# A change to a kernel

A Trainium2 kernel in raw Bass. Each change is traced through the code before it is run; then its result is given, and at the end why.

## The inputs

From the reference program:

~~~python
kernel_name = 'mk_flamingo_gated_d2_seqx_r4_e5d1b3'
~~~

The reference program's inputs, by name, type and shape:

~~~text
x: float32 [8, 100, 256]
ctx_768: float32 [8, 361, 192]
g_xattn: float32 [2]
g_ffn: float32 [2]
L0_xattn_Wq: float32 [256, 256]
L0_xattn_bq: float32 [256]
L0_xattn_Wk: float32 [192, 256]
L0_xattn_bk: float32 [256]
L0_xattn_Wv: float32 [192, 256]
L0_xattn_bv: float32 [256]
L0_xattn_W1: float32 [256, 512]
L0_xattn_b1: float32 [512]
L0_xattn_W2: float32 [512, 256]
L0_xattn_b2: float32 [256]
L0_ffn_w_router: float32 [256, 8]
L0_ffn_w1: float32 [8, 256, 1024]
L0_ffn_b1: float32 [8, 1024]
L0_ffn_w2: float32 [8, 1024, 256]
L0_ffn_b2: float32 [8, 256]
L1_xattn_W_d2v: float32 [256, 192]
L1_xattn_b_d2v: float32 [256]
L1_xattn_W_img: float32 [256, 256]
L1_xattn_b_img: float32 [256]
L1_xattn_W_txt: float32 [256, 256]
L1_xattn_b_txt: float32 [256]
L1_xattn_W_att0: float32 [128, 256]
L1_xattn_b_att0: float32 [128]
L1_xattn_W_att1: float32 [128, 256]
L1_xattn_b_att1: float32 [128]
L1_xattn_W_f1: float32 [1024, 512]
L1_xattn_b_f1: float32 [1024]
L1_xattn_W_f2: float32 [256, 1024]
L1_xattn_b_f2: float32 [256]
L1_ffn_sim_matrix: float32 [256, 16]
L1_ffn_gates: float32 [16]
L1_ffn_q_proj: float32 [16, 256, 128]
L1_ffn_k_proj: float32 [16, 256, 128]
L1_ffn_v_proj: float32 [16, 256, 128]
L1_ffn_o_proj: float32 [16, 128, 256]
~~~

## The kernel

This version passes the check below. Parts that the changes do not touch are left out, as marked.

~~~python
from contextlib import ExitStack
import concourse.bass as bass
import numpy as np
from concourse import mybir
ALU = mybir.AluOpType
ACT = mybir.ActivationFunctionType
AX = mybir.AxisListType
F32 = mybir.dt.float32
BF16 = mybir.dt.bfloat16
I32 = mybir.dt.int32
U32 = mybir.dt.uint32
RMAX = bass.bass_isa.ReduceOp.max
RADD = bass.bass_isa.ReduceOp.add
P = 128
B, N, D = 8, 100, 256
T = B * N
HT = T // 2
M, DT = 361, 192
KC = DT // 2
H, HD = 16, 16
CH = [(0, 121), (121, 121), (242, 119)]
CW = 121
F0 = 512
E0, FE = 8, 1024
KF = FE // P
# ... lines 26 to 31 stand in the diff
VW = HD + 1
EXTRA = [[(0, j) for j in range(0, 6)], [(0, j) for j in range(6, 12)], [(0, j) for j in range(12, 16)], [], [],
# ... lines 34 to 36 left out
EPS = 1e-5
BIG = 1e30
# ... lines 39 to 45 stand in the diff
COLS = {"bq": 0, "bk": 2, "b1": 4, "d2v": 8, "img": 10, "att": 12, "txt": 14, "f1": 16, "bv": 24}
COLS_W = 28
ROWS = {"bv": (0, 256), "b2": (256, 512), "att": (512, 768), "f2": (768, 1024),
        "gates": (1024, 1040), "gx": (1040, 1042), "gf": (1042, 1044)}
ROWS_W = 1044
TERN = {}
# ... lines 52 to 57 left out
TERN_NAMES = list(TERN)
# ... lines 59 to 66 left out
UNIT, CHAIN = {}, {}
# ... lines 68 to 76 left out
def shape_constants():
    c = np.zeros((P, CONST_W), np.float32)
    def put(name, value):
        a, b = CONST[name]
        c[:, a:b][:value.shape[0]] = value
    i = np.arange(P)
    put("ident", np.eye(P, dtype=np.float32))
    put("ones", np.ones((P, P), np.float32))
    put("before", (i[:N, None] < i[None, :N]).astype(np.float32))
    put("quadmask", (i[:, None] % 64 // HD == i[None, :4]).astype(np.float32))
    put("rowmask", np.stack([i % 64 < 3, (i % 64 >= 32) & (i % 64 < 35)], 1).astype(np.float32))
# ... lines 88 to 94 stand in the diff
    return c
def flamingo(nc, d):
    ctx = ExitStack()
    with ctx:
        def sb(name, shape, dt=F32):
            return ctx.enter_context(nc.sbuf_tensor(name, shape, dt))
# ... lines 101 to 103 left out
        cols = sb("cols", [P, COLS_W])
        rows = sb("rows", [P, ROWS_W])
        tern = sb("tern", [P, TERN_W], BF16)
        x = sb("x", [N, B, D])
        xn_region = sb("xn", [P, B * D])
        xn = xn_region[0:N, :].rearrange("p (b d) -> p b d", b=B)
        xT = sb("xT", [P, 2, T])
        ws = sb("ws", [P, 2, 7])
        wabs = sb("wabs", [P, 14])
        scol = sb("scol", [P, 64])
        kvT = sb("kvT", [P, 2, B, M])
        kvt_region = sb("kvt", [P, 3 * B * 2 * P])
        kvt = kvt_region[0:CW, :].rearrange("p (c b a n) -> p c b a n", c=3, b=B, a=2)
        avg = sb("avg", [P, 2, B])
# ... lines 118 to 124 stand in the diff
        psum = [banks[:, i, :] for i in range(8)]
        def const(name, n=P):
            a, b = CONST[name]
            return consts[0:n, a:b]
        ident = const("ident")
        def raw(name):
            p, w, _ = TERN[name]
            home = stage if name == "f1" else region
            return home[0:p, RAW[name]:RAW[name] + w]
        def weight(name):
            p, w, at = TERN[name]
            return tern[0:p, at:at + w]
        ctx_a = region[:, 0:5776].rearrange("p (k b m) -> p k b m", k=2, b=B)
        qc = stage[:, 4096:6984].bitcast(BF16).rearrange("p (k b m) -> p k b m", k=2, b=B)
# ... lines 139 to 165 left out
        e_b1 = [cut(KF) for _ in range(2)]
        e_b2 = [cut(D) for _ in range(2)]
        xs = [cut(D) for _ in range(2)]
        xsT = [cut(D).rearrange("p (k s) -> p k s", k=2) for _ in range(2)]
        hsT = [cut(KF * SLOTS).rearrange("p (m s) -> p m s", m=KF) for _ in range(2)]
        ys = [cut(D) for _ in range(2)]
        y_tok = cut(B * D)[0:N].rearrange("p (b n) -> p b n", b=B)
# ... lines 173 to 177 left out
        bprobsT = [cut(3 * N)[0:CW] for _ in range(2)]
# ... lines 179 to 212 left out
        tmp256 = sb("tmp256", [N, 2, D])
        small = sb("small", [N, 6, B, E1])
        lg, l_a, l_b, l_c, l_d, l_c2 = (small[:, n] for n in range(6))
        nm3 = small[:, 0:4].rearrange("p n b e -> p (n b e)").bitcast(BF16)\
            .rearrange("p (u w i z) -> p u w i z", u=2, w=4, i=4)
# ... lines 218 to 228 stand in the diff
        top_w = sb("top_w", [N, B])
        umax = sb("umax", [P, 16])
        sim = sb("sim", [P, 2, E1])
        simsq = sb("simsq", [P, 2, E1])
# ... lines 233 to 248 stand in the diff
            "sq_done", "simsq_done", "simn_mm", "lg_mm", "lg_act", "lg_vec", "w_done", "wT_mm", "wT_out",
# ... lines 250 to 255 left out
        block = ctx.enter_context(nc.Block())
# ... lines 257 to 263 stand in the diff
            sp.dma_start(cols[:, 0:24], d["cols"]).then_inc(S["w_kv_in"], 16)
            sp.dma_start(w_a[0:KC, 512:1536], d["w_a"][0:KC, 512:1536]).then_inc(S["w_kv_in"], 16)
            for part, (b0, b1) in enumerate(CTX_PARTS):
                sp.dma_start(ctx_a[0:KC, :, b0:b1], d["ctxT"][:, :, b0:b1]).then_inc(S[f"ctx_in{part}"], 16)
                if part == 1:
                    sp.dma_start(consts[:, :], d["consts"]).then_inc(S["consts_in"], 16)
                if part == 2:
                    sp.dma_start(w_a[:, 0:512], d["w_a"][:, 0:512]).then_inc(S["w_q_in"], 16)
            sp.dma_start(raw("f2"), d["t_f2"]).then_inc(S["f2_in"], 16)
# ... lines 273 to 285 left out
            def load_expert_2(u, e):
                sp.dma_start(e_w2[u], d["e_w2"][e]).then_inc(S[f"w2_in{u}"], 16)
            def load_bias(u, e):
                sp.dma_start(e_b1[u], d["e_b1"][e]).then_inc(S[f"w2_in{u}"], 16)
                sp.dma_start(e_b2[u], d["e_b2"][bass.ds(e, 1), :].to_broadcast([P, D])).then_inc(S[f"w2_in{u}"], 16)
            sp.wait_ge(S["quantised"], 3)
            for u in range(2):
                load_expert(u, u)
            sp.wait_ge(S["x1_done"], B)
# ... lines 295 to 300 stand in the diff
                sp.wait_ge(S["y_mm"], t - 1)
                load_expert_2(u, e)
                sp.wait_ge(S["y_out"], t + 1)
                load_bias(u, e)
            with sp.Fori(1, E0 // 2) as i:
                for u in range(2):
                    reload(u, i * 2 + u, i * 2 + u)
            sp.wait_ge(S["te_done"], 1)
            with sp.Fori(0, OVER // 2) as i:
# ... lines 310 to 315 stand in the diff
                sp.dma_start(p_w[u], d["p_qkv"][e]).then_inc(S[f"p_in{u}"], 16)
# ... lines 317 to 348 left out
        def _(pool):
# ... lines 350 to 380 left out
            pool.partition_all_reduce(wabs[:, 12:14], wabs[:, 5:7], P, RADD).then_inc(S["w_abs_all"], 1)
# ... lines 382 to 385 left out
            for b in range(6, B):
# ... lines 387 to 416 stand in the diff
        @block.vector
        def _(dve):
            steps = [0]
            def link(ins):
                steps[0] += 1
                ins.then_inc(S["dve_step"], 1)
                dve.wait_ge(S["dve_step"], steps[0])
            def token_stats(b):
                return dve.bn_stats(stats[:, b, :], x[:, b, :])
            def layernorm(k, last_stats):
# ... lines 427 to 433 left out
                for b in range(B):
                    dve.tensor_scalar(xn[:, b, :], x[:, b, :], mv[:, b, 0:1], rstd[:, b:b + 1],
                                      ALU.subtract, ALU.mult).then_inc(S["ln_out"], 1)
            def scale_of(n, col, w):
                dve.wait_ge(S["max_all"], n)
                link(dve.tensor_scalar(scol[:, col + 2:col + 3], scol[:, col + 1:col + 2], 1e-8, 1.0 / 127.0,
                                       ALU.max, ALU.mult))
                link(dve.reciprocal(scol[:, col + 3:col + 4], scol[:, col + 2:col + 3]))
                a = TERN_NAMES.index(w[0])
                link(dve.tensor_scalar(scol[:, 40 + a:40 + a + len(w)], ws[:, 0, a:a + len(w)],
                                       scol[:, col + 2:col + 3], None, ALU.mult))
# ... lines 445 to 451 stand in the diff
            dve.memset(small[:, 0:4], 0.0)
            dve.memset(v_all[:, :, :, :, HD:VW].rearrange("p r c h w -> p (r c h) w"), 1.0).then_inc(S["v_ones"], 1)
            link(dve.memset(scol[:, :], 0.0))
            def ctx_maximum(part):
                b0, b1 = CTX_PARTS[part]
                dve.wait_ge(S[f"ctx_in{part}"], 16)
# ... lines 458 to 467 left out
            dve.tensor_reduce(scol[0:KC, 0:1], umax[0:KC, 0:5], AX.X, ALU.max).then_inc(S["max_part"], 1)
# ... lines 469 to 474 left out
            def thresholds(a, b):
                for i, name in list(enumerate(TERN_NAMES))[a:b]:
                    p, w, _ = TERN[name]
# ... lines 478 to 489 left out
            def ternarise(*names):
                for name in names:
                    i, p = TERN_NAMES.index(name), TERN[name][0]
                    link(dve.tensor_scalar(weight(name), raw(name), ws[0:p, 1, i:i + 1], None,
                                           ALU.is_lt))
                    above(name)
# ... lines 496 to 507 left out
                dve.tensor_reduce(scol[:, col:col + 1], umax[:, :], AX.X, ALU.max).then_inc(S["max_part"], 1)
            def score_maxima(b, w):
                for h in range(2):
                    dve.wait_ge(S["x_mm"], 2 * (4 * b + w) + h + 1)
                    at_h = 4 * (w % 2) + 2 * h + w // 2
# ... lines 513 to 525 left out
            def normalise(b):
# ... lines 527 to 529 left out
                dve.tensor_tensor(tmp256[:, 0, :].rearrange("p (h w) -> p h w", h=H), sums[:, :, 0:HD],
                                  recip[:, :, None].to_broadcast([N, H, HD]), ALU.mult).then_inc(S["on_done"], 1)
# ... lines 532 to 535 left out
            quantise(qc[0:KC], ctx_a[0:KC], kvT[0:KC, :, :, :], 0, KC).then_inc(S["quantised"], 1)
# ... lines 537 to 542 stand in the diff
                        score_maxima(n + 1, w)
# ... lines 544 to 547 left out
                            chain_scale(0, 4)
# ... lines 549 to 554 stand in the diff
                    normalise(n - 1)
                if n == 3:
                    scale_of(2, 4, ("img",))
                    quantise(qc[:, :, 0:4], ctx_a[:, :, 0:4], ctx_a[:, :, 0:4], 4)
                if n == 4:
                    quantise(qc[:, :, 4:8], ctx_a[:, :, 4:8], ctx_a[:, :, 4:8], 4).then_inc(S["quantised"], 1)
            chain_scale(1, 8)
# ... lines 562 to 567 stand in the diff
                    dve.wait_ge(S["y0_mm"], b + 1)
                    link(dve.tensor_tensor(tmp256[:, b % 2, :], psum[b % 4][0:N, 0:D], rows[0:N, 256:512],
                                           ALU.add))
                    dve.scalar_tensor_tensor(x[:, b, :], tmp256[:, b % 2, :], tg[0:N, 0:1], x[:, b, :],
                                             ALU.mult, ALU.add).then_inc(S["x1_done"], 1)
# ... lines 573 to 577 left out
            lg8, a8, b8 = lg[:, :, 0:E0], l_a[:, :, 0:E0], l_b[:, :, 0:E0]
            def over_e(t, n=E0):
                return t[:, :, None].to_broadcast([N, B, n])
            def along_b(row, n=E0):
                return row[:, None, :].to_broadcast([N, B, n])
            link(dve.tensor_copy(lg8, psum[0][0:N, 0:B * E0].rearrange("p (b e) -> p b e", b=B)))
            link(dve.tensor_reduce(r_a[:, :], lg8, AX.X, ALU.max))
            dve.tensor_tensor(a8, lg8, over_e(r_a), ALU.subtract).then_inc(S["logit_a"], 1)
# ... lines 586 to 638 stand in the diff
                    dve.wait_ge(S[f"w2_in{u}"], i * 48 + 48)
                    for m in range(4, 8):
                        dve.tensor_scalar(hsT[u][:, m, :], psum[2 * u + 1][:, (m - 4) * P:(m - 3) * P],
                                          e_b1[u][:, m:m + 1], 0.0, ALU.add, ALU.max).then_inc(S["h_out_v"], 1)
                    dve.wait_ge(S["y_mm"], i * 2 + (u + 1))
                    dve.wait_ge(S[f"y_stored{u}"], i * 16 + 16)
# ... lines 645 to 651 stand in the diff
                    dve.wait_ge(S["x2_done"], b)
                    ins = token_stats(b - 1)
            layernorm(3, ins)
            dve.wait_ge(S["xT_ready"], 12)
            dve.tensor_reduce(scol[:, 12:13], xT[:, :, :], AX.XY, ALU.max, apply_absolute_value=True)\
                .then_inc(S["max_part"], 1)
# ... lines 658 to 683 left out
            dve.tensor_tensor(scol[:, 16:17], umax[:, 0:1], umax[:, 1:2], ALU.max).then_inc(S["max_part"], 1)
# ... lines 685 to 693 left out
            dve.tensor_reduce(scol[:, 20:21], umax[:, :], AX.X, ALU.max).then_inc(S["max_part"], 1)
# ... lines 695 to 734 left out
                link(dve.tensor_tensor(l_c[:, :, :], l_c[:, :, :], along_b(const("rev16", N), E1), ALU.mult))
# ... lines 736 to 794 left out
            for b in range(B):
                dve.wait_ge(S["y_turned"], b + 1)
                dve.scalar_tensor_tensor(x[:, b, :], psum[4 + b % 4][0:N, 0:D], tg[0:N, 3:4], x[:, b, :],
                                         ALU.mult, ALU.add).then_inc(S["x4_done"], 1)
        @block.scalar
        def _(act):
# ... lines 801 to 807 stand in the diff
            def layernorm(k):
                act.wait_ge(S["ln_var"], k)
                act.activation(std[:, :], var[:, :], ACT.Sqrt).then_inc(S["ln_std"], 1)
                for n in range(4):
                    kk, half = n // 2, n % 2
                    act.wait_ge(S["ln_turned"], 4 * (k - 1) + n + 1)
                    act.copy(xT[:, kk, half * HT:(half + 1) * HT], psum[4 + n][:, 0:HT]).then_inc(S["xT_ready"], 1)
            def context_out(b):
                for m in range(2):
                    act.wait_ge(S["ctx_mm"], 5 * b + m + 1)
                    act.activation(kT[:, m, b, :], psum[(5 * b + m) % 4][:, 0:M], ACT.Identity,
                                   bias=cols[:, 2 + m:3 + m]).then_inc(S["ctx_out"], 1)
# ... lines 820 to 833 left out
            for n in range(4):
                m, half = n // 2, n % 2
                act.wait_ge(S["q_mm"], n + 1)
                act.activation(qT[:, m, half * HT:(half + 1) * HT], psum[4 + n][:, 0:HT], ACT.Identity,
                               bias=cols[:, 26 + m:27 + m], scale=0.25).then_inc(S["q_out"], 1)
# ... lines 839 to 859 left out
            def heads_out(b):
                act.wait_ge(S["f_mm"], b + 1)
                for k in range(2):
                    act.activation(qT[:, k, b * N:(b + 1) * N], psum[7][:, k * N:(k + 1) * N], ACT.Identity,
                                   bias=cols[:, COLS["bv"] + k:COLS["bv"] + k + 1]).then_inc(S["o_out"], 1)
# ... lines 865 to 867 left out
            for n in range(B + 2):
# ... lines 869 to 871 left out
                for u in range(12):
# ... lines 873 to 877 left out
                    if n < B:
                        c, g = u // 4, u % 4
                        rows_c, y = CH[c][1], UNIT[n, u]
# ... lines 881 to 885 left out
            for n in range(8):
                m, half = n // 2, n % 2
                act.wait_ge(S["h0_mm"], n + 1)
                act.activation(h0T[:, m, half * HT:(half + 1) * HT], psum[4 + n % 4][:, 0:HT], ACT.Relu,
                               bias=cols[:, 4 + m:5 + m]).then_inc(S["h0_out"], 1)
            layernorm(2)
            act.wait_ge(S["logit_a"], 1)
            act.activation(l_a[:, :, 0:E0], l_a[:, :, 0:E0], ACT.Exp).then_inc(S["logit_e"], 1)
# ... lines 894 to 907 stand in the diff
                    act.wait_ge(S["h_mm"], i * 4 + (2 * u + 1))
                    act.wait_ge(S[f"w2_in{u}"], i * 48 + 48)
                    for m in range(4):
# ... lines 911 to 919 stand in the diff
                m, half = n // 2, n % 2
                act.wait_ge(S["txt_mm"], n + 1)
                act.activation(fT[:, m, half * HT:(half + 1) * HT], psum[n][:, 0:HT], ACT.Identity,
                               bias=cols[:, 14 + m:15 + m], scale=scol[:, 42:43]).then_inc(S["txt_out"], 1)
            for a in range(2):
                for n in range(B + 3):
# ... lines 926 to 931 left out
                    if n < B:
                        b, slot = n, (B * a + n) % 3
# ... lines 934 to 939 left out
            for n in range(16):
                m, half = n // 2, n % 2
                act.wait_ge(S["f1_mm"], n + 1)
                act.activation(h1T[:, m, half * HT:(half + 1) * HT], psum[4 + n % 4][:, 0:HT], ACT.Relu,
                               bias=cols[:, 16 + m:17 + m], scale=scol[:, 45:46]).then_inc(S["f1_out"], 1)
# ... lines 945 to 978 left out
        def _(pe):
# ... lines 980 to 1011 left out
            pe.wait_ge(S["consts_in"], 16)
# ... lines 1013 to 1015 left out
            pe.wait_ge(S["xT_ready"], 4)
            for n in range(4):
# ... lines 1018 to 1039 stand in the diff
            wd, wi = ternary("d2v", D), ternary("img", D)
            wa = [ternary("att0", P), ternary("att1", P)]
            a0 = TERN["att0"][2]
            wkv = tern[:, a0:a0 + 512].rearrange("p (a k n) -> p k a n", a=2, k=2)
# ... lines 1044 to 1150 left out
            for n in range(8):
                m, half = n // 2, n % 2
# ... lines 1153 to 1158 left out
            for b in range(B):
                if b >= 4:
                    pe.wait_ge(S["x1_done"], b - 3)
                layer(psum[b % 4][0:N, 0:D], lambda k: h0T[:, k, b * N:(b + 1) * N],
                      lambda k: w_2[:, k, :], 1, 4).then_inc(S["y0_mm"], 1)
            turn_tokens(2)
            pe.wait_ge(S["xT_ready"], 8)
            for b in range(B):
# ... lines 1167 to 1183 stand in the diff
                ins.then_inc(S["xs_turned"], 1)
            pe.wait_ge(S["xs_in0"], 16)
            turn_tile(0)
            with pe.Fori(0, TILES // 2) as i:
                for u in range(2):
                    pe.wait_ge(S[f"w1_in{u}"], i * 16 + 16)
                    pe.wait_ge(S["xs_out"], i * 2 + (u + 1))
# ... lines 1191 to 1203 left out
                    pe.wait_ge(S[f"w2_in{u}"], i * 48 + 48)
                    pe.wait_ge(S["y_out"], i * 2 + (u + 1))
                    for m in range(KF):
                        if m % 4 == 0:
                            pe.wait_ge(S["h_out_a" if m == 0 else "h_out_v"], i * 8 + (4 * u + 12))
                        ins = pe.matmul(psum[4 + u][:, 0:D], hsT[u][:, m, :], e_w2[u][:, m, :],
                                        start=m == 0, stop=m == KF - 1)
# ... lines 1211 to 1216 stand in the diff
            wt = ternary("txt", D)
            for n in range(4):
                m, half = n // 2, n % 2
                layer(psum[n][:, 0:HT], lambda k: wt[:, k, m * P:(m + 1) * P],
                      lambda k: qx[:, k, half * HT:(half + 1) * HT], 2, 2).then_inc(S["txt_mm"], 1)
            for a in range(2):
                pe.wait_ge(S["fsum_done"], a + 1)
                pe.wait_ge(S["xT_ready"], 12)
                for n in range(B + 4):
# ... lines 1226 to 1230 left out
                    if 2 <= n <= B + 1:
# ... lines 1232 to 1235 left out
                        for c, (c0, rows_c) in enumerate(CH):
                            ins = pe.transpose(psum[3 + b % 2][0:rows_c, c * N:(c + 1) * N],
                                               bprobs[(B * a + b) % 3][:, c0:c0 + rows_c], ident[0:N, 0:N])
                        ins.then_inc(S["bturned"], 1)
                    if n >= 4:
                        b = n - 4
                        pe.wait_ge(S["bturn_out"], B * a + b + 1)
# ... lines 1243 to 1251 stand in the diff
            wf1, wf2 = ternary("f1", BIT_F), ternary("f2", D)
            for n in range(16):
                m, half = n // 2, n % 2
# ... lines 1255 to 1360 left out
def kernel(x, ctx_768, g_xattn, g_ffn, **w):
# ... lines 1362 to 1367 left out
    cols = np.concatenate([w[n].reshape(-1, P).T for n in (
        "L0_xattn_bq", "L0_xattn_bk", "L0_xattn_b1", "L1_xattn_b_d2v", "L1_xattn_b_img", "L1_xattn_b_att0",
        "L1_xattn_b_att1", "L1_xattn_b_txt", "L1_xattn_b_f1")], axis=1)
    rows = np.concatenate([np.asarray(a).reshape(-1) for a in (
        w["L0_xattn_bv"], w["L0_xattn_b2"], w["L1_xattn_b_att0"], w["L1_xattn_b_att1"], w["L1_xattn_b_f2"],
        w["L1_ffn_gates"], g_xattn, g_ffn)])[None]
# ... lines 1374 to 1406 left out
    dram = {k: nc.dram_tensor("in_" + k, v.shape, mybir.dt.from_np(v.dtype), kind="ExternalInput").ap()
            for k, v in arrays.items()}
    dram["x_slots"] = nc.dram_tensor("x_slots", ((TILES + 2) * SLOTS, D), F32).ap()
    dram["y_slots"] = nc.dram_tensor("y_slots", (TILES * SLOTS, D), F32).ap()
    dram["w_dram"] = nc.dram_tensor("w_dram", (E1, T), F32).ap()
    dram["out"] = nc.dram_tensor("out", (B, N, D), F32, kind="ExternalOutput").ap()
# ... lines 1413 to 1415 left out
~~~

## The check

Each version is built for the chip and then run in the instruction-level simulator with its race detector on. The run must end, and the outputs must be finite and agree with the reference within bounds. A version can fail by a data race, a semaphore race, a deadlock, NaN or inf, wrong values, a read of memory that it has not written, or a refusal by the build. The simulator fills memory that was never written with NaN and refuses most reads of bytes that still belong to an earlier tile.

## Change 1, to the kernel above

~~~diff
--- before.py
+++ after.py
@@ -26,6 +26,7 @@
 SLOTS = P
 OVER = T // SLOTS
 TILES = E0 + OVER
+SPARES = 6
 E1, HE = 16, 128
 BIT_F = 1024
 STAGE = 14004
@@ -39,7 +40,8 @@
 CONST = {}
 _at = 0
 for _name, _w in (("ident", P), ("ones", P), ("before", N), ("quadmask", 4), ("rowmask", 2), ("lower", E0 * E0),
-                  ("bounds", OVER), ("base", E0), ("rev8", E0), ("rev16", E1), ("over", OVER)):
+                  ("bounds", OVER), ("base", E0), ("rev8", E0), ("rev16", E1), ("over", OVER),
+                  ("slot", SLOTS), ("token", B), ("spare", TILES)):
     CONST[_name] = (_at, _at + _w)
     _at += _w
 CONST_W = _at
@@ -88,7 +90,10 @@
     e = np.arange(E0)
     put("lower", np.tile((e[None, :] < e[:, None]).astype(np.float32).reshape(1, -1), (P, 1)))
     put("bounds", np.tile(np.arange(1, OVER + 1, dtype=np.float32) * SLOTS, (P, 1)))
-    put("base", np.tile(e.astype(np.float32) * SLOTS, (P, 1)))
+    put("base", np.tile(e.astype(np.float32), (P, 1)))
+    put("slot", np.tile(np.arange(SLOTS, dtype=np.float32), (P, 1)))
+    put("token", (i[:N, None] + N * np.arange(B)[None]).astype(np.float32))
+    put("spare", (T + i[:SLOTS, None] + SLOTS * (np.arange(TILES)[None] % SPARES)).astype(np.float32))
     put("rev8", np.tile((E0 - e).astype(np.float32), (P, 1)))
     put("rev16", np.tile((E1 - np.arange(E1)).astype(np.float32), (P, 1)))
     put("over", np.tile(np.arange(OVER, dtype=np.float32), (P, 1)))
@@ -118,7 +123,7 @@
         w_a = sb("w_a", [P, 1552])
         stats = sb("stats", [N, B, 6])
         tile_expert = sb("tile_expert", [1, OVER], I32)
-        slot_of = sb("slot_of", [N, B], U32)
+        token_of = sb("token_of", [SLOTS, TILES], U32)
         region = sb("region", [P, 11552])
         stage = sb("stage", [P, STAGE])
         banks = ctx.enter_context(nc.psum_tensor("bank", [P, 8, 512], F32))
@@ -218,11 +223,18 @@
         r_a = sb("r_a", [N, B])
         r_b = sb("r_b", [N, B])
         r_c = sb("r_c", [N, B])
-        onehot = sb("onehot", [N, B, E0])
-        seen = sb("seen", [N, B + 1, E0])
+        lead = stage[0:N, 0:4 * 12 * E0].rearrange("p (z b e) -> p z b e", z=4, b=12)
+        onehot = lead[:, 0, 4:12, :]
+        at_slot = stage[0:N, 512:512 + B * SLOTS].rearrange("p (b s) -> p b s", b=B)
+        at_tile = stage[0:N, 1664:1664 + B * 2 * TILES].rearrange("p (b z t) -> p b z t", b=B, z=2)
+        bias_row = sb("bias_row", [1, D])
+        v_scale = sb("v_scale", [P, 4])
         rank = sb("rank", [N, B, E0])
         ex_a = sb("ex_a", [N, E0, E0])
         extra = sb("extra", [N, E0])
+        r_d = sb("r_d", [N, B])
+        r_s = sb("r_s", [N, B])
+        spare = sb("spare", [SLOTS, TILES])
         extra_base = sb("extra_base", [N, E0])
         count = sb("count", [N, E0])
         te = sb("te", [N, OVER])
@@ -233,16 +245,16 @@
         simn = sb("simn", [N, E1])
         sig = sb("sig", [N, E1])
         nsq = sb("nsq", [N, B])
-        zero_tile = sb("zero_tile", [P, D])
+        zero_tile = sb("zero_tile", [P, D // 4])
         S = {n: sem(n) for n in (
             "small_in", "x_in", "raw_in", "ctx_in0", "ctx_in1", "ctx_in2", "ctx_in3", "ctx_in4", "consts_in", "w_q_in", "ffn_in", "w_abs", "w_abs_all", "tern_ready",
             "ln_var", "ln_std", "ln_out", "ln_turned", "xT_ready",
-            "max_part", "max_all", "quantised", "layer_mm", "layer_out", "kv_mm", "kv_out",
+            "max_part", "max_all", "quantised", "kv_mm", "kv_out", "v_scale", "xn_stored", "placed", "inverse_mm", "inverse_done",
             "q_mm", "q_out",
             "pv_mm", "o_out",
             "h0_mm", "h0_out", "y0_mm", "x1_done",
-            "logit_mm", "logit_a", "logit_e", "onehot_done", "rank_mm", "slot_done", "te_done", "zeroed",
-            "scattered", "w1_in0", "w1_in1", "w2_in0", "w2_in1", "xs_in0", "xs_in1", "xs_turned", "xs_out",
+            "logit_mm", "logit_a", "logit_e", "onehot_done", "rank_mm", "te_done", "zeroed",
+            "w1_in0", "w1_in1", "w2_in0", "w2_in1", "xs_in0", "xs_in1", "xs_turned", "xs_out",
             "h_mm", "h_out_a", "h_out_v", "y_mm", "y_out", "y_stored0", "y_stored1", "gathered0", "gathered1", "gathered2", "gathered3", "x2_done",
             "txt_mm", "txt_out", "fsum_done", "bs_mm", "bmax", "bexp", "bnorm", "bturned", "bturn_out",
             "bpv_mm", "f_done", "f1_mm", "f1_out", "q1_done", "f2_mm", "h1_scale", "h1_scaled", "x3_done",
@@ -257,7 +269,7 @@
         def add_out(dve, a, b):
             dve.wait_ge(S["bpv_mm"], B * a + b + 1)
             dst = fT[:, :, b * N:(b + 1) * N]
-            dve.scalar_tensor_tensor(dst, psum[5 + b % 2][:, None, 0:N].to_broadcast([P, 2, N]), 0.1, dst,
+            dve.scalar_tensor_tensor(dst, psum[5 + b % 2][:, None, 0:N].to_broadcast([P, 2, N]), v_scale[:, a:a + 1], dst,
                                      ALU.mult, ALU.add).then_inc(S["f_done"], 1)
         @block.sync
         def _(sp):
@@ -295,6 +307,11 @@
             for u in range(2):
                 load_expert_2(u, u)
                 load_bias(u, u)
+            for half in range(2):
+                at_h = slice(4 * half, 4 * half + 4)
+                sp.wait_ge(S["ln_out"], B + 4 * half + 4)
+                sp.dma_start(d["x_slots"][half * HT:(half + 1) * HT, :].rearrange("(b n) d -> n b d", b=4),
+                             xn[:, at_h, :]).then_inc(S["xn_stored"], 16)
             def reload(u, t, e):
                 sp.wait_ge(S["h_mm"], t * 2 - 2)
                 load_expert(u, e)
@@ -310,6 +327,13 @@
                 for u in range(2):
                     e = sp.value_load(tile_expert[0:1, bass.ds(i * 2 + u, 1)], min_val=0, max_val=E0 - 1)
                     reload(u, i * 2 + (E0 + u), e)
+            for u in range(2):
+                sp.wait_ge(S[f"y_stored{u}"], 16 * (TILES // 2 + 1))
+            for pair in range(4):
+                at_p = slice(2 * pair, 2 * pair + 2)
+                sp.dma_start(y_tok[:, at_p, :],
+                             d["y_slots"][2 * N * pair:2 * N * (pair + 1), :].rearrange("(b n) d -> n b d", b=2))\
+                    .then_inc(S[f"gathered{pair}"], 16)
             def load_weights(u, e):
                 sp.dma_start(w_bc[u], d["w_dram"][bass.ds(e, 1), :].to_broadcast([P, T])).then_inc(S[f"wb_in{u}"], 16)
             def load_proj(u, e):
@@ -387,30 +411,34 @@
                 spread_q(b)
             reduce_all(3, 8, RMAX)
             pool.wait_ge(S["zero_tile_set"], 1)
-            for t in range(TILES + 2):
-                pool.dma_start(d["x_slots"][t * SLOTS:(t + 1) * SLOTS, :], zero_tile[:, :])\
+            for t in range(SPARES):
+                r0 = T + t * SLOTS
+                pool.dma_start(d["x_slots"][r0:r0 + SLOTS, :].rearrange("s (z d) -> s z d", z=4),
+                                zero_tile[0:SLOTS, None, :].to_broadcast([SLOTS, 4, D // 4]))\
                     .then_inc(S["zeroed"], 16)
-            pool.wait_ge(S["zeroed"], 16 * (TILES + 2))
-            pool.wait_ge(S["slot_done"], 1)
-            for b in range(B):
-                pool.indirect_dma_start(out=d["x_slots"], out_offset=bass.IndirectOffsetOnAxis(
-                    ap=slot_of[:, b:b + 1], axis=0), in_=xn[:, b, :], in_offset=None).then_inc(S["scattered"], 16)
-            pool.wait_ge(S["scattered"], 16 * B)
-            def load_tile(u, t):
-                pool.dma_start(xs[u], d["x_slots"][bass.ds(t * SLOTS, SLOTS), :]).then_inc(S[f"xs_in{u}"], 16)
-            load_tile(0, 0)
-            load_tile(1, 1)
-            with pool.Fori(0, TILES // 2) as i:
-                for u in range(2):
-                    pool.wait_ge(S["xs_turned"], i * 2 + (u + 1))
-                    load_tile(u, i * 2 + (u + 2))
+            def gather_tile(t):
+                pool.indirect_dma_start(out=xs[t % 2][0:SLOTS, :], out_offset=None, in_=d["x_slots"],
+                                        in_offset=bass.IndirectOffsetOnAxis(
+                                            ap=token_of[:, min(t, TILES - 1):min(t, TILES - 1) + 1], axis=0))\
+                    .then_inc(S[f"xs_in{t % 2}"], 16)
+            def scatter_tile(t):
+                pool.indirect_dma_start(out=d["y_slots"], out_offset=bass.IndirectOffsetOnAxis(
+                    ap=token_of[:, t:t + 1], axis=0), in_=ys[t % 2][0:SLOTS, :], in_offset=None)\
+                    .then_inc(S[f"y_stored{t % 2}"], 16)
+            pool.wait_ge(S["zeroed"], 16 * SPARES)
+            pool.wait_ge(S["xn_stored"], 32)
+            pool.wait_ge(S["inverse_done"], 1)
+            gather_tile(0)
+            gather_tile(1)
+            for t in range(TILES):
+                if t + 2 < TILES + 1:
+                    pool.wait_ge(S["xs_turned"], t + 1)
+                    gather_tile(t + 2)
+                pool.wait_ge(S["y_out"], t + 3)
+                scatter_tile(t)
             for u in range(2):
-                pool.wait_ge(S[f"xs_in{u}"], 16 * (TILES // 2 + 1))
+                pool.wait_ge(S[f"xs_in{u}"], 16 * (TILES // 2 + 1 - u))
                 pool.wait_ge(S[f"y_stored{u}"], 16 * (TILES // 2 + 1))
-            for b in range(B):
-                pool.indirect_dma_start(out=y_tok[:, b, :], out_offset=None, in_=d["y_slots"],
-                                        in_offset=bass.IndirectOffsetOnAxis(ap=slot_of[:, b:b + 1], axis=0))\
-                    .then_inc(S[f"gathered{b // 2}"], 16)
             reduce_all(4, 12, RMAX)
             reduce_all(5, 16, RMAX)
             reduce_all(6, 20, RMAX)
@@ -445,7 +473,6 @@
             def quantise(out, src, tmp, col, p=P):
                 link(dve.tensor_scalar(tmp, src, scol[0:p, col + 3:col + 4], MAGIC, ALU.mult, ALU.add))
                 return dve.tensor_scalar(out, tmp, MAGIC, None, ALU.subtract)
-            dve.sem_inc(S["kv_out"], 6)
             dve.sem_inc(S["h_out_v"], 8)
             dve.sem_inc(S["y_out"], 2)
             dve.memset(wabs[:, :], 0.0)
@@ -537,6 +564,11 @@
             dve.wait_ge(S["w_abs_all"], 2)
             thresholds(5, 7)
             ternarise("f2")
+            def ternarise_f1(part):
+                i, at_p = TERN_NAMES.index("f1"), slice(1024 * part, 1024 * part + 1024)
+                link(dve.tensor_scalar(weight("f1")[:, at_p], raw("f1")[:, at_p], ws[:, 1, i:i + 1], None, ALU.is_lt))
+                link(dve.scalar_tensor_tensor(weight("f1")[:, at_p], raw("f1")[:, at_p], wabs[:, i:i + 1],
+                                              weight("f1")[:, at_p], ALU.is_gt, ALU.subtract))
             for n in range(B + 1):
                 for w in range(4):
                     if n + 1 < B:
@@ -549,6 +581,8 @@
                     if w >= 2 and n < B:
                         for layer_n, j in EXTRA[n][2 * w - 4:2 * w - 2]:
                             chain_maximum(layer_n, j)
+                    if n == B - 1:
+                        ternarise_f1(w)
                 if n + 1 < B:
                     split_maxima(n + 1)
                 if n >= 1:
@@ -562,6 +596,15 @@
             dve.tensor_scalar(avg[:, :, :], avg[:, :, :], 1.0 / M, None, ALU.mult)
             scale_of(3, 8, ("att0", "att1"))
             quantise(qc, ctx_a, ctx_a, 8).then_inc(S["quantised"], 1)
+            dve.memset(lead[:, :, 0:4, :], 0.0)
+            dve.tensor_scalar(v_scale[:, 0:2], scol[:, 43:45], 0.1, None, ALU.mult)
+            dve.wait_ge(S["small_in"], 16 * 5)
+            dve.wait_ge(S["consts_in"], 16)
+            link(dve.reciprocal(v_scale[:, 2:4], scol[:, 43:45]))
+            for a in range(2):
+                ins = dve.tensor_scalar(bias_row[0:1, a * P:(a + 1) * P], rows[0:1, 512 + a * P:512 + (a + 1) * P],
+                                        v_scale[0:1, 2 + a:3 + a], None, ALU.mult)
+            ins.then_inc(S["v_scale"], 1)
             dve.wait_ge(S["gates_done"], 1)
             for b in range(B + 1):
                 if b < B:
@@ -586,53 +629,58 @@
             link(dve.tensor_tensor(b8, lg8, over_e(r_a), ALU.is_equal))
             link(dve.tensor_tensor(b8, b8, along_b(const("rev8", N)), ALU.mult))
             link(dve.tensor_reduce(r_b[:, :], b8, AX.X, ALU.max))
-            dve.memset(seen[:, 0, :], 0.0)
-            link(dve.tensor_tensor(onehot[:, :, :], b8, over_e(r_b), ALU.is_equal))
-            for b in range(B):
-                ins = dve.tensor_tensor(seen[:, b + 1, :], seen[:, b, :], onehot[:, b, :], ALU.add)
-                if b < B - 1:
+            link(dve.tensor_tensor(onehot, b8, over_e(r_b), ALU.is_equal))
+            for z in range(3):
+                ins = dve.tensor_tensor(lead[:, z + 1, 4:12, :], lead[:, z, 4:12, :],
+                                        lead[:, z, 4 - 2 ** z:12 - 2 ** z, :], ALU.add)
+                if z < 2:
                     link(ins)
             ins.then_inc(S["onehot_done"], 1)
             dve.wait_ge(S["rank_mm"], 1)
             dve.tensor_copy(rank[:, :, :], psum[1][0:N, 0:B * E0].rearrange("p (b e) -> p b e", b=B))
             link(dve.tensor_copy(count[:, :], psum[2][0:N, 0:E0]))
-            link(dve.tensor_tensor(ex_a[:, :, 0:OVER], count[:, :, None].to_broadcast([N, E0, OVER]),
-                                   const("bounds", N)[:, None, :].to_broadcast([N, E0, OVER]), ALU.is_gt))
-            link(dve.tensor_reduce(extra[:, :], ex_a[:, :, 0:OVER], AX.X, ALU.add))
-            link(dve.tensor_tensor(ex_a[:, :, :], extra[:, None, :].to_broadcast([N, E0, E0]),
-                                   const("lower", N).rearrange("p (a b) -> p a b", a=E0), ALU.mult))
-            link(dve.tensor_reduce(extra_base[:, :], ex_a[:, :, :], AX.X, ALU.add))
-            link(dve.tensor_tensor(count[:, :], extra[:, :], extra_base[:, :], ALU.add))
+            dve.tensor_tensor(ex_a[:, :, 0:OVER], count[:, :, None].to_broadcast([N, E0, OVER]),
+                              const("bounds", N)[:, None, :].to_broadcast([N, E0, OVER]), ALU.is_gt)
+            link(dve.tensor_tensor(rank[:, :, :], rank[:, :, :], onehot, ALU.mult))
+            dve.tensor_reduce(extra[:, :], ex_a[:, :, 0:OVER], AX.X, ALU.add)
+            link(dve.tensor_reduce(r_a[:, :], rank[:, :, :], AX.X, ALU.add))
+            dve.tensor_tensor(ex_a[:, :, :], extra[:, None, :].to_broadcast([N, E0, E0]),
+                              const("lower", N).rearrange("p (a b) -> p a b", a=E0), ALU.mult)
+            dve.tensor_tensor(l_b[:, :, 0:E0], onehot, along_b(const("base", N)), ALU.mult)
+            link(dve.tensor_tensor(l_d[:, :, 0:OVER], r_a[:, :, None].to_broadcast([N, B, OVER]),
+                                   along_b(const("bounds", N), OVER), ALU.is_ge))
+            dve.tensor_reduce(extra_base[:, :], ex_a[:, :, :], AX.X, ALU.add)
+            dve.tensor_reduce(r_b[:, :], l_b[:, :, 0:E0], AX.X, ALU.add)
+            link(dve.tensor_reduce(r_d[:, :], l_d[:, :, 0:OVER], AX.X, ALU.add))
+            dve.tensor_tensor(count[:, :], extra[:, :], extra_base[:, :], ALU.add)
+            dve.scalar_tensor_tensor(r_s[:, :], r_d[:, :], -float(SLOTS), r_a[:, :], ALU.mult, ALU.add)
+            link(dve.tensor_scalar(extra[:, :], extra_base[:, :], float(E0 - 1), None, ALU.add))
+            link(dve.tensor_tensor(l_c[:, :, 0:E0], onehot, along_b(extra), ALU.mult))
+            link(dve.tensor_reduce(r_c[:, :], l_c[:, :, 0:E0], AX.X, ALU.add))
+            link(dve.tensor_tensor(r_c[:, :], r_c[:, :], r_b[:, :], ALU.subtract))
+            dve.tensor_tensor(r_b[:, :], r_b[:, :], r_d[:, :], ALU.add)
+            link(dve.scalar_tensor_tensor(r_c[:, :], r_d[:, :], 1.0, r_c[:, :], ALU.is_ge, ALU.mult))
+            link(dve.tensor_tensor(r_c[:, :], r_c[:, :], r_b[:, :], ALU.add))
+            link(dve.tensor_tensor(at_tile[:, :, 1, :], r_c[:, :, None].to_broadcast([N, B, TILES]),
+                                   along_b(const("slot", N)[:, 0:TILES], TILES), ALU.is_equal))
+            dve.tensor_tensor(at_tile[:, :, 0, :], at_tile[:, :, 1, :],
+                              const("token", N)[:, :, None].to_broadcast([N, B, TILES]), ALU.mult)
+            dve.tensor_tensor(at_slot, along_b(const("slot", N), SLOTS),
+                              r_s[:, :, None].to_broadcast([N, B, SLOTS]), ALU.is_equal).then_inc(S["placed"], 1)
+            dve.wait_ge(S["inverse_mm"], 1)
+            link(dve.scalar_tensor_tensor(spare[:, :], psum[3][0:SLOTS, TILES:2 * TILES], 0.0,
+                                          const("spare", SLOTS), ALU.is_equal, ALU.mult))
+            dve.tensor_tensor(token_of[:, :], psum[3][0:SLOTS, 0:TILES], spare[:, :], ALU.add)\
+                .then_inc(S["inverse_done"], 1)
             link(dve.tensor_tensor(ex_a[:, 0:OVER, :], count[:, None, :].to_broadcast([N, OVER, E0]),
                                    const("over", N)[:, :, None].to_broadcast([N, OVER, E0]), ALU.is_le))
             link(dve.tensor_reduce(te[:, :], ex_a[:, 0:OVER, :], AX.X, ALU.add))
             dve.tensor_scalar(tile_expert[0:1, :], te[0:1, :], float(E0 - 1), None, ALU.min)\
                 .then_inc(S["te_done"], 1)
-            link(dve.tensor_scalar(extra[:, :], extra_base[:, :], float(E0 - 1), float(SLOTS), ALU.add, ALU.mult))
-            dve.tensor_tensor(rank[:, :, :], rank[:, :, :], onehot[:, :, :], ALU.mult)
-            dve.tensor_tensor(l_b[:, :, 0:E0], onehot[:, :, :], along_b(const("base", N)), ALU.mult)
-            link(dve.tensor_tensor(l_c[:, :, 0:E0], onehot[:, :, :], along_b(extra), ALU.mult))
-            dve.tensor_reduce(r_a[:, :], rank[:, :, :], AX.X, ALU.add)
-            dve.tensor_reduce(r_b[:, :], l_b[:, :, 0:E0], AX.X, ALU.add)
-            link(dve.tensor_reduce(r_c[:, :], l_c[:, :, 0:E0], AX.X, ALU.add))
-            link(dve.tensor_tensor(r_c[:, :], r_c[:, :], r_b[:, :], ALU.subtract))
-            link(dve.scalar_tensor_tensor(r_c[:, :], r_a[:, :], float(SLOTS), r_c[:, :], ALU.is_ge, ALU.mult))
-            link(dve.tensor_tensor(r_b[:, :], r_b[:, :], r_a[:, :], ALU.add))
-            dve.tensor_tensor(slot_of[:, :], r_b[:, :], r_c[:, :], ALU.add).then_inc(S["slot_done"], 1)
             dve.wait_ge(S["logit_e"], 1)
             link(dve.tensor_reduce(r_a[:, :], a8, AX.X, ALU.add))
             link(dve.reciprocal(top_w[:, :], r_a[:, :]))
             link(dve.tensor_scalar(top_w[:, :], top_w[:, :], tg[0:N, 2:3], None, ALU.mult))
-            ternarise("f1")
-            with dve.Fori(0, B) as b:
-                for c, (_, rows_c) in enumerate(CH):
-                    dve.wait_ge(S["kv_mm"], b * 3 + (c + 1))
-                    for a in range(2):
-                        dve.scalar_tensor_tensor(
-                            kvt[0:rows_c, c, b, a, :], psum[c][0:rows_c, a * P:(a + 1) * P],
-                            scol[0:rows_c, 43 + a:44 + a],
-                            rows[0:rows_c, 512 + a * P:512 + (a + 1) * P], ALU.mult, ALU.add)\
-                            .then_inc(S["kv_out"], 1)
             with dve.Fori(0, TILES // 2) as i:
                 for u in range(2):
                     dve.wait_ge(S["h_mm"], i * 4 + (2 * u + 2))
@@ -645,7 +693,7 @@
                     dve.tensor_tensor(ys[u], psum[4 + u][:, 0:D], e_b2[u], ALU.add).then_inc(S["y_out"], 1)
             for b in range(B + 1):
                 if b < B:
-                    dve.wait_ge(S[f"gathered{b // 2}"], 32)
+                    dve.wait_ge(S[f"gathered{b // 2}"], 16)
                     dve.scalar_tensor_tensor(x[:, b, :], y_tok[:, b, :], top_w[:, b:b + 1], x[:, b, :],
                                              ALU.mult, ALU.add).then_inc(S["x2_done"], 1)
                 if b >= 1:
@@ -801,7 +849,6 @@
             act.dma_start(x[:, :, :], d["x"].rearrange("b n d -> n b d")).then_inc(S["x_in"], 16)
             for name in TERN_NAMES[:5]:
                 act.dma_start(raw(name), d["t_" + name]).then_inc(S["raw_in"], 16)
-            act.sem_inc(S["layer_out"], 4)
             act.sem_inc(S["h_out_a"], 8)
             for u in range(2):
                 act.sem_inc(S[f"y_stored{u}"], 16)
@@ -894,14 +941,18 @@
             def turn_tile(u, value):
                 act.wait_ge(S["xs_turned"], value)
                 act.copy(xsT[u], psum[6 + u][:, 0:D].rearrange("p (k s) -> p k s", k=2)).then_inc(S["xs_out"], 1)
-            act.wait_ge(S["quantised"], 3)
-            with act.Fori(0, B // 2) as i:
-                for u in range(2):
-                    for m in range(2):
-                        act.wait_ge(S["layer_mm"], i * 4 + (2 * u + m + 1))
-                        act.activation(kvT[:, m, i * 2 + u, :], psum[4 + 2 * u + m][:, 0:M], ACT.Identity,
-                                       bias=cols[:, COLS["att"] + m:COLS["att"] + m + 1],
-                                       scale=scol[:, 43 + m:44 + m]).then_inc(S["layer_out"], 1)
+            def last_context_out(b):
+                for m in range(2):
+                    act.wait_ge(S["kv_mm"], 5 * b + m + 1)
+                    act.activation(kvT[:, m, b, :], psum[4 + (5 * b + m) % 4][:, 0:M], ACT.Identity,
+                                   bias=cols[:, COLS["att"] + m:COLS["att"] + m + 1],
+                                   scale=scol[:, 43 + m:44 + m]).then_inc(S["kv_out"], 1)
+                for c, (_, rows_c) in enumerate(CH):
+                    act.wait_ge(S["kv_mm"], 5 * b + c + 3)
+                    act.copy(kvt[0:rows_c, c, b, :, :].rearrange("p a n -> p (a n)"),
+                             psum[4 + (5 * b + 2 + c) % 4][0:rows_c, 0:D]).then_inc(S["kv_out"], 1)
+            for b in range(6):
+                last_context_out(b)
             turn_tile(0, 1)
             with act.Fori(0, TILES // 2) as i:
                 for u in range(2):
@@ -911,9 +962,8 @@
                         act.activation(hsT[u][:, m, :], psum[2 * u][:, m * P:(m + 1) * P], ACT.Relu,
                                        bias=e_b1[u][:, m:m + 1]).then_inc(S["h_out_a"], 1)
                     turn_tile(1 - u, i * 2 + (u + 2))
-                    act.wait_ge(S["y_out"], i * 2 + (u + 3))
-                    act.dma_start(d["y_slots"][bass.ds((i * 2 + u) * SLOTS, SLOTS), :], ys[u])\
-                        .then_inc(S[f"y_stored{u}"], 16)
+            last_context_out(6)
+            last_context_out(7)
             layernorm(3)
             act.wait_ge(S["quantised"], 4)
             for n in range(4):
@@ -1018,22 +1068,26 @@
                 m, half = n // 2, n % 2
                 layer(psum[4 + n][:, 0:HT], lambda k: w_q[:, k, m * P:(m + 1) * P],
                       lambda k: xT[:, k, half * HT:(half + 1) * HT], 2, 2).then_inc(S["q_mm"], 1)
-            def last_context_layer():
-                pe.wait_ge(S["quantised"], 3)
-                with pe.Fori(0, B // 2) as i:
-                    for u in range(2):
-                        for m in range(2):
-                            pe.wait_ge(S["layer_out"], i * 4 + (2 * u + m + 1))
-                            for k in range(2):
-                                ins = pe.matmul(psum[4 + 2 * u + m][:, 0:M], wa[m][:, k, :], qc[:, k, i * 2 + u, :],
-                                                start=k == 0, stop=k == 1)
-                            ins.then_inc(S["layer_mm"], 1)
-                        for c, (c0, rows_c) in enumerate(CH):
-                            pe.wait_ge(S["kv_out"], i * 12 + (6 * u + 2 * c + 2))
-                            for k in range(2):
-                                ins = pe.matmul(psum[c][0:rows_c, 0:D], qc[:, k, i * 2 + u, c0:c0 + rows_c],
-                                                wkv[:, k], start=k == 0, stop=k == 1)
-                            ins.then_inc(S["kv_mm"], 1)
+            def last_context_layer(b):
+                if b == 0:
+                    pe.wait_ge(S["quantised"], 3)
+                    pe.wait_ge(S["xT_ready"], 8)
+                for m in range(2):
+                    j = 5 * b + m
+                    if j >= 4:
+                        pe.wait_ge(S["kv_out"], j - 3)
+                    for k in range(2):
+                        ins = pe.matmul(psum[4 + j % 4][:, 0:M], wa[m][:, k, :], qc[:, k, b, :],
+                                        start=k == 0, stop=k == 1)
+                    ins.then_inc(S["kv_mm"], 1)
+                for c, (c0, rows_c) in enumerate(CH):
+                    j = 5 * b + 2 + c
+                    if j >= 4:
+                        pe.wait_ge(S["kv_out"], j - 3)
+                    for k in range(2):
+                        ins = pe.matmul(psum[4 + j % 4][0:rows_c, 0:D], qc[:, k, b, c0:c0 + rows_c],
+                                        wkv[:, k], start=k == 0, stop=k == 1)
+                    ins.then_inc(S["kv_mm"], 1)
             def ternary(name, n):
                 w = weight(name).rearrange("p (k n) -> p k n", n=n)
                 return w
@@ -1167,17 +1221,25 @@
                 ins = layer(psum[0][0:N, b * E0:(b + 1) * E0], lambda k: xT[:, k, b * N:(b + 1) * N],
                             lambda k: w_r[:, k, :], 1, 2)
             ins.then_inc(S["logit_mm"], 1)
+            last_context_layer(0)
             pe.wait_ge(S["onehot_done"], 1)
-            oh = onehot[:, :, :].rearrange("p b e -> p (b e)")
-            before = seen[:, 0:B, :].rearrange("p b e -> p (b e)")
+            oh = onehot.rearrange("p b e -> p (b e)")
+            before = lead[:, 3, 3:11, :].rearrange("p b e -> p (b e)")
             ones = const("ones", N)[:, 0:N]
-            pe.matmul(psum[2][0:N, 0:E0], ones, seen[:, B, :], start=True, stop=True)
+            pe.matmul(psum[2][0:N, 0:E0], ones, lead[:, 3, 11, :], start=True, stop=True)
             pe.matmul(psum[1][0:N, 0:B * E0], const("before", N), oh, start=True, stop=False)
             pe.matmul(psum[1][0:N, 0:B * E0], ones, before, start=False, stop=True).then_inc(S["rank_mm"], 1)
-            pe.wait_ge(S["slot_done"], 1)
-            last_context_layer()
-            pe.wait_ge(S["kv_out"], 6 * (B + 1))
-            pe.wait_ge(S["layer_out"], 20)
+            for b in range(1, 4):
+                last_context_layer(b)
+            pe.wait_ge(S["placed"], 1)
+            for b in range(B):
+                ins = pe.matmul(psum[3][0:SLOTS, 0:2 * TILES], at_slot[:, b, :],
+                                at_tile[:, b].rearrange("p z t -> p (z t)"), start=b == 0, stop=b == B - 1)
+            ins.then_inc(S["inverse_mm"], 1)
+            last_context_layer(4)
+            last_context_layer(5)
+            pe.wait_ge(S["kv_out"], 5 * 6)
+            pe.wait_ge(S["inverse_done"], 1)
             def turn_tile(u):
                 for k in range(2):
                     ins = pe.transpose(psum[6 + u][:, k * P:(k + 1) * P], xs[u][:, k * P:(k + 1) * P], ident)
@@ -1211,6 +1273,10 @@
                     ins.then_inc(S["y_mm"], 1)
             pe.wait_ge(S["y_out"], TILES + 2)
             pe.wait_ge(S["xs_out"], TILES + 1)
+            last_context_layer(6)
+            last_context_layer(7)
+            pe.wait_ge(S["kv_out"], 5 * B)
+            pe.wait_ge(S["v_scale"], 1)
             turn_tokens(3)
             pe.wait_ge(S["quantised"], 4)
             pe.wait_ge(S["txt_ready"], 1)
@@ -1243,9 +1309,11 @@
                         if B * a + b >= 2:
                             pe.wait_ge(S["f_done"], B * a + b - 1)
                         for c, (c0, rows_c) in enumerate(CH):
-                            ins = pe.matmul(psum[5 + b % 2][:, 0:N], kvt[0:rows_c, c, b, a, :],
-                                            bprobsT[b % 2][0:rows_c, c * N:(c + 1) * N],
-                                            start=c == 0, stop=c == 2)
+                            pe.matmul(psum[5 + b % 2][:, 0:N], kvt[0:rows_c, c, b, a, :],
+                                      bprobsT[b % 2][0:rows_c, c * N:(c + 1) * N],
+                                      start=c == 0, stop=False)
+                        ins = pe.matmul(psum[5 + b % 2][:, 0:N], bias_row[0:1, a * P:(a + 1) * P],
+                                        const("ones", 1)[:, 0:N], start=False, stop=True)
                         ins.then_inc(S["bpv_mm"], 1)
             pe.wait_ge(S["quantised"], 5)
             pe.wait_ge(S["f_done"], 2 * B)
~~~

### Trace

1. Hunks in order.
- Constants: `SPARES = 6`; "slot", "token", "spare" added (128+8+14 columns); "base" loses its factor SLOTS.
- Buffers: `slot_of` becomes `token_of [SLOTS, TILES]`; `lead`, `at_slot`, `at_tile` are laid in `stage`; `bias_row`, `v_scale`, `r_d`, `r_s`, `spare` are new; `zero_tile` shrinks.
- Semaphores: `layer_mm`, `layer_out`, `slot_done`, `scattered` go; `v_scale`, `xn_stored`, `placed`, `inverse_mm`, `inverse_done` come.
- `add_out` scales by `v_scale`.
- SP stores `xn` to `x_slots` and later loads `y_tok` in four DMAs.
- Pool zeroes spare rows, gathers tiles by `token_of`, scatters `ys`.
- DVE ternarises f1 at n == 7, makes `bias_row`, scans the one-hots, builds the inverse map; its kvt loop goes.
- ACT evacuates both K and V of the last context, six batches before the experts and two after.
- PE spreads the context layers on banks 4 to 7, uses bank 3 for the inverse and adds a K=1 bias matmul.

2. Sizes. SLOTS=128, OVER=800//128=6, TILES=14. `lead` is columns 0:384, `at_slot` 512:1536, `at_tile` 1664:1664+224=1888. All end below `qc` at 4096. Per partition, additions are about 600 (consts) + 1024 + 16 + 64 + 56 + 24 bytes, and removals 256 + 288 + 768. Net growth is about 0.5 KiB; the total cannot be formed.

3. Is raw f1 in `stage` dead when `lead` is written? `ternarise_f1(w)` runs for w=0..3 at n=7, covering columns 0:4096, with both instructions inside `link`. That width fits `qc` beginning at 4096; the RAW and TERN tables are left out. `dve.memset(lead[:, :, 0:4, :], 0.0)` comes later on the same queue, after those links. The early call uses `ws[:, 1, i]` and `wabs[:, i]` as thresholds, after `thresholds(5, 7)`. The body of `above` is left out, so the positive threshold's home cannot be confirmed, but nothing printed contradicts it.

4. The scan. Plane 0 entries 4..11 hold the one-hots; entries 0..3 of all four planes are zero. Shifts are 1 (3:11), 2 (2:10), 4 (0:8), so plane 3 entry 4+b is the inclusive prefix. `before` is entries 3..10, exclusive, and entry 3 is a memset zero. Entry 11 is the total. The three matmuls therefore produce the former rank and count.

5. Inverse arithmetic. Take rank 130 in expert e=2: r_d counts bounds ≤130, so 1; r_s = 130−128 = 2. `extra` becomes extra_base+7, r_c = extra_base+7−2, and r_b = 2+1 = 3. Multiplied by (r_d≥1) and added: extra_base+8, which is the first overflow tile of e. Rank 5 gives tile 2, slot 5. `te` is computed from `count` = extra+extra_base as before. Does any read there see an unfinished write? Each dependent pair has a `link` between: `ex_a` before `extra` by the rank link, `extra_base` and `r_b` before use by the r_d link, `r_s` by several. Those links wait on a later DVE instruction's completion, which covers the queue ahead; the Trainium skill states VectorE as strict FIFO.

6. The map. The PSUM tile has columns 0:14 token sum and 14:28 occupancy, contracted over 100 partitions for eight b. At most one token meets a given (slot, tile), so values are 0..799 exactly. An empty cell adds 800+s+128·(t mod 6), at most 1567, inside both 2048 rows of `x_slots` and 1792 of `y_slots`. Within one column all indices are distinct, as the Trainium skill's DMA page demands for a scatter. Scatters t and t+6 share spare rows; both use `y_stored{t%2}`, which DVE waits on before writing the next `ys[u]`, so they are ordered.

7. Are all gathered rows written? SP stores rows 0:400 at ln_out ≥ 12 and 400:800 at ≥ 16, matching the second layernorm's eight increments from 8. Pool zeroes 800:1568 in six DMAs. Pool waits `zeroed` 96, `xn_stored` 32 and `inverse_done`. The third layernorm overwrites `xn` only after `gathered`, which descends from those waits. This closes.

8. Tile loop counts. Gathers run 0..14: eight on xs_in0, seven on xs_in1; the final waits 128 and 112 match. Gather t+2 waits xs_turned t+1. Scatter t waits y_out t+3; with the initial 2, tile t's add brings exactly t+3. y_stored starts at 16 and ends at 16+112=128, the value awaited by Pool and SP. Can a scatter meet DVE's first wait in place of ACT's increment? It cannot, since scatter u follows y_out, which follows that wait. No circle: gather t+2 is issued before Pool blocks on y_out for tile t, and PE's step t needs at most tile t+1. `gathered{pair}` gets 16 and DVE waits 16.

9. PSUM banks. b=0 waits xT_ready 8, which frees banks 4 to 7 after the turned tokens. Index j waits kv_out j−3: j=4 waits for evacuation 0 of the same bank. ACT drains 5 per batch in the same order. Before the experts PE waits kv_out 30 and inverse_done, so banks 3 to 7 are drained; banks 0 to 2 were read by DVE earlier than inverse_done. After the loop, y_out 16 and xs_out 15 free banks 4 to 7; j=30..39 follow, and kv_out 40 precedes `turn_tokens(3)`. No collision remains.

10. Deadlock around routing. ACT performs exp after logit_a and then drains contexts. PE's context 0 needs kv_out 1, which needs only logit_a from DVE. DVE waits rank_mm, then inverse_mm; PE reaches both with ACT's help. Nothing closes a circle. DVE's `small_in` wait for 80 depends on DMAs in left-out lines.

11. Does the late read of `qc` by contexts 6 and 7 meet an expert buffer? Initial expert loads and xs already ran beside `qc` reads. For xsT, hsT, ys, y_tok the start of `cut` is left out; the listed cuts from e_b1 to y_tok sum to 6160, and 6984+6160 = 13144 fits under 14004. That is consistent with starting past `qc`, not proved.

12. Bias path. kvt now holds raw products; bprobs are normalised, so scale·(Σp·raw + bias/scale) reproduces the old value, times 0.1 through `v_scale[:, a]`. `bias_row` is written at partition 0 after linked reciprocal, and PE waits `v_scale`. The matmul takes K=1, M=128, N=100, start False, stop True; each group begins with c=0 start. Removing ACT's quantised wait is covered because kv_mm follows PE's own wait for quantised 3.

13. Weighing. No printed line yields a failure. The riskiest new access is `qc` read across the expert loop; the printed part closes bank use, while the buffer layout is only consistent. The next is the scatter by `token_of`, closed by distinct spares and y_stored. The forecast is a pass, with doubt left for the unseen layout and counts.

Verdict before the run: it passes the check (chance of passing: 74 in 100).

### Result

The version failed with a data race.

~~~text
RaceCondition: Single-core race (core 0)
WRITE(extra) without proper synchronization with prior op READ(extra) which is DVE instruction #306, but this WRITE is only synchronized with DVE instructions through #305.
Prior Instruction I-1074 : DVE TensorTensor wait:S[dve_step]>=92 out=[dt.float32@count_set:[[8, 100], [1, 8]]] in=[dt.float32@extra_set:[[8, 100], [1, 8]], dt.float32@extra_base_set:[[8, 100], [1, 8]]] op=AluOpType.add 
Current Instruction I-1076 : DVE TensorScalarPtr out=[dt.float32@extra_set:[[8, 100], [1, 8]]] in=[dt.float32@extra_base_set:[[8, 100], [1, 8]], 7] op0=AluOpType.add reverse0=False op1=AluOpType.bypass reverse1=False apply_transpose=False is_tensor_scalar_addr=False is_scalar_tensor_tensor=False is_tensor_tensor_scan=False negate_second_output=False  update:S[dve_step]++1
~~~

## Trying a fix

The message names a write after a read. DVE instruction #306, the `count` add, reads `extra`; the current `tensor_scalar` writes `extra` while synchronized only through #305. In the routing block the `link` on the `r_d` reduction is the last wait. The `count` add and the `r_s` operation follow without one, then `extra` is overwritten with `extra_base` plus 7. The change set this off by placing the overwrite there; before, the linked `te` work stood between them. Step 5 examined only reads of unfinished writes. One repair is a completion wait between #306 and the overwrite. Linking the `r_s` operation supplies it, since its completion covers the earlier `count` add, and one wait serves both. The other printed rewrites of `rank`, `ex_a`, `count`, `r_b` and `r_c` each follow a link after their last read.

~~~diff
--- before.py
+++ after.py
@@ -654,5 +654,5 @@
             link(dve.tensor_reduce(r_d[:, :], l_d[:, :, 0:OVER], AX.X, ALU.add))
             dve.tensor_tensor(count[:, :], extra[:, :], extra_base[:, :], ALU.add)
-            dve.scalar_tensor_tensor(r_s[:, :], r_d[:, :], -float(SLOTS), r_a[:, :], ALU.mult, ALU.add)
+            link(dve.scalar_tensor_tensor(r_s[:, :], r_d[:, :], -float(SLOTS), r_a[:, :], ALU.mult, ALU.add))
             link(dve.tensor_scalar(extra[:, :], extra_base[:, :], float(E0 - 1), None, ALU.add))
             link(dve.tensor_tensor(l_c[:, :, 0:E0], onehot, along_b(extra), ALU.mult))
~~~

The overwrite of `extra` now starts after the `r_s` operation has completed, and the `count` add precedes that operation on the same in-order engine. `link` counts its own steps, so later waits shift consistently, and no buffer grows. The wait depends only on DVE itself, so it closes no circle. What remains is a second fault hidden behind this one, in the scatter, the expert loop or the unseen layout; the printed lines show none. Chance of passing: 83 in 100.

The patched version stopped with an error in the simulator.

~~~text
RuntimeError: Attempt to update semaphore #157 y_stored0 in software dma but it must start at 0 and instead its value is 16
~~~

### A second try, on top of the first

The run shows that the race on `extra` is gone and that a second fault, which it hid, now appears. A software DMA updates `y_stored0` while its value is 16. ACT's opening loop adds 16 to `y_stored0` and `y_stored1`. The change moved the stores of `ys` from ACT to Pool's `scatter_tile`, whose software DMA requires a start at 0; the Trainium skill's DMA page also asks for 0 at first DMA use. Step 8 counted from 16 without that rule. The repair removes the loop, so all four thresholds fall by 16: DVE's becomes `i * 16`, and those of SP and Pool become `16 * (TILES // 2)`, the seven scatters of each buffer. Moving the stores back to ACT would undo the scatter. The increments of `h_out_a`, `h_out_v` and `y_out` touch no DMA semaphore.

~~~diff
--- before.py
+++ after.py
@@ -329,5 +329,5 @@
                     reload(u, i * 2 + (E0 + u), e)
             for u in range(2):
-                sp.wait_ge(S[f"y_stored{u}"], 16 * (TILES // 2 + 1))
+                sp.wait_ge(S[f"y_stored{u}"], 16 * (TILES // 2))
             for pair in range(4):
                 at_p = slice(2 * pair, 2 * pair + 2)
@@ -439,5 +439,5 @@
             for u in range(2):
                 pool.wait_ge(S[f"xs_in{u}"], 16 * (TILES // 2 + 1 - u))
-                pool.wait_ge(S[f"y_stored{u}"], 16 * (TILES // 2 + 1))
+                pool.wait_ge(S[f"y_stored{u}"], 16 * (TILES // 2))
             reduce_all(4, 12, RMAX)
             reduce_all(5, 16, RMAX)
@@ -690,5 +690,5 @@
                                           e_b1[u][:, m:m + 1], 0.0, ALU.add, ALU.max).then_inc(S["h_out_v"], 1)
                     dve.wait_ge(S["y_mm"], i * 2 + (u + 1))
-                    dve.wait_ge(S[f"y_stored{u}"], i * 16 + 16)
+                    dve.wait_ge(S[f"y_stored{u}"], i * 16)
                     dve.tensor_tensor(ys[u], psum[4 + u][:, 0:D], e_b2[u], ALU.add).then_inc(S["y_out"], 1)
             for b in range(B + 1):
@@ -851,6 +851,4 @@
                 act.dma_start(raw(name), d["t_" + name]).then_inc(S["raw_in"], 16)
             act.sem_inc(S["h_out_a"], 8)
-            for u in range(2):
-                act.sem_inc(S[f"y_stored{u}"], 16)
             def layernorm(k):
                 act.wait_ge(S["ln_var"], k)
~~~

Both semaphores now start at 0 and end at 112. At loop index i the DVE wait for 16i covers every earlier scatter from that `ys` buffer; the next scatter follows the `y_out` that comes after this wait. Index 0 passes at once. The risks are a use of `y_stored` in a left-out line and a further fault in the expert loop or the last block, which this run stopped short of. The printed counts agree, so a pass is likelier. Chance of passing: 82 in 100.

The patched version passed the check.

The run confirms both repairs together; the patched version was not run on a chip. The patch cures both faults, with the `r_s` link tested ahead of the other hunks. It gives up only the overlap of the `r_s` line with the overwrite; the scatter stays. The second cause's "all four thresholds" is false: three wait lines change. The first forecast's "the printed lines show none" is false: ACT's `act.sem_inc(S[f"y_stored{u}"], 16)` was printed.

## Why change 1 failed

The race rests on the checker's rule that queue order alone does not synchronize two VectorE instructions, reads before writes included. In the passing kernel the count add was itself inside `link`.

The second rule: a semaphore that a software DMA updates must be 0 at its first use, as the simulator and the Trainium skill's DMA page require. In the passing kernel ACT issued those stores, so the preload met no software DMA.

On a chip harm from the race is unlikely (not run): the Trainium skill gives VectorE a strict FIFO. Its measured same-engine staleness is read-after-write and vanishes with one intervening DVE op, which the `r_s` line is here. That measurement is not of write-after-read, and the checker is stricter.

The trace in hindsight. Step 5 went wrong. It asked "Does any read there see an unfinished write?", which tests read-after-write only; the reuse of `extra` as a destination was never tried against its earlier readers. It also leaned on "the Trainium skill states VectorE as strict FIFO". FIFO supports the view that a wait on a later instruction covers earlier ones, but it supplies no wait where none is written.

Step 13's "No printed line yields a failure" is false: the unlinked count add with the overwrite of `extra` after it, and the preload of `y_stored` with Pool's scatter, were all printed.

Step 8 went wrong too. Its "y_stored starts at 16" adds up, but the scatters had moved to Pool's software DMA, for which that start is refused. Step 13 ranked the scatter as the second risk and called it "closed by distinct spares and y_stored"; the order held, while the starting value did not. The patched version keeps that order with a start at 0.

To carry over. When a change drops `link` from DVE instructions or reorders them, list for each later write every earlier unlinked reader of that buffer as well as every writer, and require a wait between them for this race detector. When a DMA moves to Pool, check also that its semaphore starts at 0.
